# A change to a kernel

A Trainium2 kernel in raw Bass. Each change is traced through the code before it is run; then its result is given, and at the end why.

## The inputs

The reference program's inputs, by name, type and shape:

~~~text
x: float32 [6250, 256]
src: int32 [100000]
dst: int32 [100000]
L0_gnn_W_layer: float32 [256, 256]
L0_gnn_b_layer: float32 [256]
L0_gnn_w_a1: float32 [1, 256]
L0_gnn_b_a1: float32 [1]
L0_gnn_w_a2: float32 [1, 256]
L0_gnn_b_a2: float32 [1]
L0_mix_wq: float32 [256, 256]
L0_mix_bq: float32 [256]
L0_mix_wk: float32 [256, 256]
L0_mix_bk: float32 [256]
L0_mix_wv: float32 [256, 256]
L0_mix_bv: float32 [256]
L0_mix_wo: float32 [256, 256]
L0_mix_bo: float32 [256]
L0_ffn_W_fx: float32 [256, 512]
L0_ffn_b_fx: float32 [512]
L0_ffn_W_x: float32 [256, 512]
L0_ffn_b_x: float32 [512]
L0_ffn_W_slice: float32 [64, 64]
L0_ffn_b_slice: float32 [64]
L0_ffn_W_q: float32 [64, 64]
L0_ffn_W_k: float32 [64, 64]
L0_ffn_W_v: float32 [64, 64]
L0_ffn_W_out: float32 [512, 256]
L0_ffn_b_out: float32 [256]
L0_ffn_temperature: float32 [1, 8, 1, 1]
~~~

## The kernel

This version passes the check below. Parts that the changes do not touch are left out, as marked.

~~~python
from contextlib import ExitStack
import concourse.bass as bass
from concourse import mybir
F32 = mybir.dt.float32
I32 = mybir.dt.int32
BF16 = mybir.dt.bfloat16
U8 = mybir.dt.uint8
ALU = mybir.AluOpType
ACT = mybir.ActivationFunctionType
AX = mybir.AxisListType.X
N = 6250
D = 256
E = 100000
R = 125
T = N // R
DC = D // 128
EP = 125
EJ = E // EP
TW = D + 2
Q = 17
CH = Q * 128
ITEMS = T + E // CH + 1
U = 3
TAIL = T % U or U
ITEMS += (TAIL - ITEMS) % U
MIN_ROUNDS, MAX_ROUNDS = (T - TAIL) // U, (ITEMS - TAIL) // U
NOBODY = 200
CHUNKS = (0, 80, 240, 480, EJ)
CW = max(hi - lo for lo, hi in zip(CHUNKS, CHUNKS[1:]))
H = 5
TA = 26
SB = 40
HEADS = 8
HD = D // HEADS
FH = 8
G = 64
INNER = FH * G
IC = INNER // 128
EPS = 1e-5
LN_EPS = 1e-5
NORM_EPS = 1e-6
SLICE_SCALE = G ** -0.5
class Arena:
    def __init__(self, tensor, start, end):
        self.tensor, self.at, self.end = tensor, start, end
    def take(self, partitions, *shape, dtype=F32):
        n = 1
        for s in shape:
            n *= s
        words = n if dtype in (F32, I32) else (n + 1) // 2 if dtype == BF16 else (n + 3) // 4
        assert self.at + words <= self.end, (self.at, words, self.end)
        ap = self.tensor[0:partitions, self.at:self.at + words]
        self.at += words
        if dtype != F32:
            ap = ap.bitcast(dtype)
        if len(shape) == 2:
            ap = ap.rearrange("p (a b) -> p a b", a=shape[0])
        if len(shape) == 3:
            ap = ap.rearrange("p (a b c) -> p a b c", a=shape[0], b=shape[1])
        return ap
def bass_gps(nc, x, src, dst, gnn_W, gnn_b, gnn_wa1, gnn_ba1, gnn_wa2, gnn_ba2,
# ... lines 62 to 64 left out
    with ctx:
        def sem(name):
            return ctx.enter_context(nc.semaphore(name))
        def row(v):
            return v.rearrange("(a d) -> a d", a=1)
        bank = [ctx.enter_context(nc.psum_tensor(f"bank{i}", [128, 512], F32)) for i in range(8)]
        X = ctx.enter_context(nc.sbuf_tensor("X", [R, T, D], F32))
        BIG_W = T * INNER
        REST_W = 14400
        big = ctx.enter_context(nc.sbuf_tensor("big", [128, BIG_W], F32))
        rest = ctx.enter_context(nc.sbuf_tensor("rest", [128, REST_W], F32))
        table = nc.dram_tensor("node_table", [N, TW], F32, kind="Internal").ap()
        slots = nc.dram_tensor("edge_slots", [(ITEMS) * CH, 2], I32, kind="Internal").ap()
# ... lines 78 to 80 left out
        iota_r = keep.take(128, 128)
# ... lines 82 to 86 left out
        WT = keep.take(128, DC, D)
# ... lines 88 to 90 left out
        with ExitStack() as _:
# ... lines 92 to 143 left out
            QT = b.take(128, DC, N)
            wq, wk, wv, wo = (b.take(128, DC, D) for _ in range(4))
            W = b.take(128, DC, D)
# ... lines 147 to 156 left out
            M = b.take(128, DC, D)
            B = b.take(128, DC, 128)
# ... lines 159 to 169 left out
            with nc.Block() as block:
                @block.sync
                def _(sp):
# ... lines 173 to 179 left out
                    for lo, hi in ((0, 112), (112, R)):
                        sp.dma_start(X[lo:hi], xv[lo:hi]).then_inc(x_in, 16)
                    def chunked(w):
                        return w.rearrange("(c p) n -> p c n", p=128)
                    def column(v):
                        return v.rearrange("(c p) -> p c", p=128)
# ... lines 186 to 239 left out
                def _(pe):
# ... lines 241 to 278 left out
                    def turn(t, u):
                        pe.wait_ge(xn_done, t + 1)
                        for c in range(DC):
                            mm = pe.transpose(bank[0][:, c * R:(c + 1) * R], xn[:, u, c * 128:(c + 1) * 128],
                                              ident[0:R, 0:R])
                        mm.then_inc(xnT_psum, 1)
                    def project(t, u, ahead):
                        pe.wait_ge(xnT_done, t + 1)
                        pe.wait_ge(av_done, 2 * t)
# ... lines 288 to 341 left out
                    def norms(t, u):
                        for c in range(DC):
                            mm = pe.matmul(bank[3 * u][:, c * R:(c + 1) * R], B[:, c, :], QT[:, c, bass.ds(t * R, R)],
                                           start=True, stop=True)
                        mm.then_inc(norm_psum, 1)
                    def mix(t):
                        pe.wait_ge(mixed, t)
                        pe.wait_ge(qn_done, t + 1)
                        for c in range(DC):
                            pe.matmul(bank[1][0:R, 0:D], qn[:, c, :], M[:, c, :], start=c == 0, stop=False)
                        pe.matmul(bank[1][0:R, 0:D], ones[0:1, 0:R], bo, start=False, stop=True).then_inc(mix_psum, 1)
                    norms(0, 0)
                    with pe.Fori(0, T // 2 - 1) as k:
# ... lines 355 to 368 left out
                def _(act):
# ... lines 370 to 378 left out
                    for c, (lo, hi) in enumerate(zip(CHUNKS[:-1], CHUNKS[1:-1])):
                        with act.Fori(0, T // H) as k:
                            for h in range(H):
                                t = H * k + h
                                act.wait_ge(scanned_s, c * T + t + 1)
                                act.copy(first[:, bass.ds(t, 1)], scanned[:, h, hi - lo - 1:hi - lo]).then_inc(carried, 1)
                    act.wait_ge(stats_done, 1)
                    act.activation(rstd, var, ACT.Sqrt).then_inc(std_done, 1)
                    def turned(t, u):
                        act.wait_ge(xnT_psum, t + 1)
                        act.copy(xnT[:, u].rearrange("p c r -> p (c r)"), bank[0][:, 0:DC * R]).then_inc(xnT_done, 1)
                    def k_and_q(t, u, ahead):
                        if ahead:
                            act.wait_ge(q_psum, t)
# ... lines 393 to 409 left out
                def _(dve):
                    n = [0]
                    def step(ins):
                        n[0] += 1
                        ins.then_inc(rk, 1)
                        dve.wait_ge(rk, n[0])
# ... lines 416 to 425 left out
                    dve.memset(signs[:, 0:1], float(EJ)).then_inc(to_count, 1)
                    dve.tensor_scalar(below, iota_r[0:EP, 0:TA], -1.0, -0.5, ALU.mult, ALU.add).then_inc(to_count, 1)
                    with dve.Fori(0, (T - TA) // 2) as k:
                        for half in range(2):
# ... lines 430 to 448 left out
                    for c, (lo, hi) in enumerate(zip(CHUNKS, CHUNKS[1:])):
                        w = hi - lo
                        tiles = tile_f[:, lo:hi]
                        if c:
                            dve.wait_ge(carried, c * T)
                        with dve.Fori(0, T // H) as k:
                            g = c * T + H * k
                            dve.wait_ge(picked, g)
                            for h in range(H):
                                dve.tensor_scalar(masks[:, h, 0:w], tiles, iota_r[0:EP, bass.ds(H * k + h, 1)], None,
                                                  ALU.is_equal).then_inc(masked, 1)
                            if hi < EJ:
                                dve.wait_ge(carried, g)
                            for h in range(H):
                                dve.wait_ge(masked, g + (h + 1))
                                dve.tensor_tensor_scan(scanned[:, h, 0:w], one_row[:, 0:w], masks[:, h, 0:w],
                                                       first[:, bass.ds(H * k + h, 1)], ALU.mult,
                                                       ALU.add).then_inc(scanned_s, 1)
                            for h in range(H):
# ... lines 468 to 471 left out
                        dve.wait_ge(chunk_psum, c + 1)
                        dve.tensor_copy(place[:, lo:hi], bank[4 + c % 2][0:EP, 0:w]
                                        ).then_inc(place_ready, w // (2 * SB))
                    step(dve.tensor_tensor(cmp, begun.unsqueeze(1).to_broadcast([EP, ITEMS, T]),
                                           iota2[0:EP].unsqueeze(2).to_broadcast([EP, ITEMS, T]), ALU.is_le))
                    step(dve.tensor_reduce(item_row, cmp, AX, ALU.add))
                    dve.memset(is_same[:, 0:1], 0.0).then_inc(flags, 1)
                    dve.memset(is_last[:, 0:1], 0.0).then_inc(flags, 1)
                    dve.memset(item_tile[:, 0:1], 0).then_inc(flags, 1)
                    dve.tensor_tensor(is_same[:, 1:ITEMS], item_row[:, 1:ITEMS], item_row[:, 0:ITEMS - 1],
                                      ALU.is_equal).then_inc(flags, 1)
                    dve.tensor_tensor(is_last[:, 1:ITEMS], item_row[:, 0:ITEMS - 1], item_row[:, 1:ITEMS],
                                      ALU.is_lt).then_inc(flags, 1)
# ... lines 485 to 518 left out
                    def normalise(t, u):
                        dve.tensor_scalar(xn[:, u, 0:D], X[:, t, :], rstd[:, bass.ds(t, 1)], shift[:, bass.ds(t, 1)],
                                          ALU.mult, ALU.add).then_inc(xn_done, 1)
# ... lines 522 to 540 left out
                    with dve.Fori(0, T // 2 - 1) as k:
                        for u in range(2):
                            t = 2 * k + u
                            dve.wait_ge(table_out[1 - u], 16 * k + (16 if u else 0))
                            dve.wait_ge(kx_psum, t)
                            normalise(t + 1, 1 - u)
# ... lines 547 to 568 left out
                    def inverses(t, u):
                        dve.wait_ge(norm_psum, t + 1)
                        dve.wait_ge(qn_done, t)
                        dve.tensor_scalar(qr.rearrange("p c r -> p (c r)"), bank[3 * u][:, 0:DC * R], NORM_EPS, None,
                                          ALU.add).then_inc(norm_eps, 1)
                        dve.wait_ge(norm_eps, t + 1)
                        dve.reciprocal(qr, qr).then_inc(norm_inv, 1)
                    def divide(t):
                        dve.wait_ge(norm_inv, t + 1)
                        dve.tensor_tensor(qn, QT[:, :, bass.ds(t * R, R)], qr, ALU.mult).then_inc(qn_done, 1)
                    def add(t):
                        dve.wait_ge(mix_psum, t + 1)
                        dve.tensor_tensor(X[:, t, :], X[:, t, :], bank[1][0:R, 0:D], ALU.add).then_inc(mixed, 1)
# ... lines 582 to 600 left out
        WL = a.take(128, DC, INNER)
        bL = a.take(R, INNER)
        after_stats = a.at
        with ExitStack() as _:
            b = Arena(big, 0, BIG_W)
            Gt = b.take(128, U, Q * TW)
            V = b.take(128, U, Q, R)
            own_T = b.take(R, Q * 128, dtype=BF16)
            item = a.take(128, U, Q * 2, dtype=I32)
            score, local = a.take(128, U, Q), a.take(128, U, Q)
            most = a.take(128, R)
            WxT, Wx = a.take(G, FH, D), a.take(128, DC, INNER)
            Wsl, bx, bsl, temp = a.take(G, G), a.take(G, FH), a.take(128, G), a.take(128, FH)
            fw_in, fw_psum, fw_done = sem("fw_in"), sem("fw_psum"), sem("fw_done")
            old, new, zn, zo, mo, fade, keepf = (a.take(R, 1) for _ in range(7))
            base = a.take(R, T)
            cm = a.take(R, 2)
            left = a.take(R, 2)
            parts = a.take(R, 3, 2, dtype=BF16)
            ident16 = a.take(128, 128, dtype=BF16)
            cm_e = a.take(128, Q, 2)
            z, weight = a.take(128, Q), a.take(128, Q)
            AGG = a.take(R, D + 1)
            An, AnT, flagT = a.take(R, D + 1), a.take(128, DC, R), a.take(1, R)
            sinv = a.take(R, 1)
            GROUPS = [range(g, min(g + 4, Q)) for g in range(0, Q, 4)]
            NG = len(GROUPS)
            PARTS = [range(8), range(8, Q)]
            assert NG == 5
            bT, bMost, bCM, bAgg, bAnT, bOut = (0, 1, 2), 3, 4, 5, 7, 6
            item_in, half_gathered, rest_gathered, half_used, used = ([sem(f"{n}{u}") for u in range(U)] for n in (
                "item_in", "half_gathered", "rest_gathered", "half_used", "used"))
            (s_set, s_score, s_v, s_most, s_mostT, s_small, s_fade, s_turned, s_cm, s_cme, s_z, s_exp, s_w, s_agg, s_an,
             s_anT, s_anTc, s_out, s_x, s_stat, s_fin) = (sem(n) for n in (
                 "set_up", "scored", "v_built", "most_done", "most_turned", "small_step", "fade_done", "own_turned",
                 "cm_psum", "cm_copied", "z_step", "exp_done", "w_built", "agg_step", "an_step", "anT_psum", "anT_copied",
                 "out_psum", "x_added", "stat_done", "final_step"))
            v_turned, marked, s_temp = sem("v_turned"), sem("marked"), sem("temp_step")
            mark = a.take(1, 1)
            SM, SZ, SA = 13, 4, 3
            with nc.Block() as block:
                @block.sync
                def _(sp):
                    with nc.allow_non_contiguous_dma(reason="columns of small vectors"):
                        sp.dma_start(Wx, W_x.rearrange("(c p) n -> p c n", p=128)).then_inc(fw_in, 16)
                        sp.dma_start(Wsl, W_slice).then_inc(fw_in, 16)
                        sp.dma_start(bx, b_x.rearrange("(h j) -> j h", h=FH)).then_inc(fw_in, 16)
                        sp.dma_start(bsl, row(b_slice).to_broadcast([128, G])).then_inc(fw_in, 16)
                        sp.dma_start(temp, temperature.rearrange("a h b c -> (a b c) h").to_broadcast([128, FH])
                                     ).then_inc(fw_in, 16)
                    more = sp.value_load(rounds, min_val=MIN_ROUNDS, max_val=MAX_ROUNDS)
                    view = slots.rearrange("(c p q) w -> c p (q w)", p=128, q=Q)
                    def load(i, u):
                        sp.wait_ge(s_score, 3 * i)
                        sp.dma_start(item[:, u, :], view[bass.ds(i, 1)].rearrange("c p f -> (c p) f")
                                     ).then_inc(item_in[u], 16)
                    with sp.Fori(0, more) as k:
                        for u in range(U):
                            load(U * k + u, u)
                    for u in range(TAIL):
                        load(U * more + u, u)
                @block.gpsimd
                def _(pool):
                    more = pool.value_load(rounds, min_val=MIN_ROUNDS, max_val=MAX_ROUNDS)
                    def gather(k, u):
                        for part, (freed, gathered) in enumerate(((half_used, half_gathered), (used, rest_gathered))):
                            pool.wait_ge(freed[u], k + 1)
                            pool.wait_ge(marked, 2 * (U * k + u) + part)
                            pool.tensor_tensor(mark, iota_r[0:1, 0:1], iota_r[0:1, 0:1], ALU.add).then_inc(marked, 1)
                            if part == 0:
                                pool.wait_ge(item_in[u], 16)
                                pool.sem_clear(item_in[u])
                            for q in PARTS[part]:
                                pool.indirect_dma_start(
                                    Gt[:, u, q * TW:(q + 1) * TW], None, table,
# ... lines 676 to 683 left out
                def _(pe):
# ... lines 685 to 697 left out
                    for h in range(FH):
                        mm = pe.matmul(bank[6][:, h * G:(h + 1) * G], bx[:, h:h + 1].to_broadcast([G, 128]), Wsl,
                                       start=True, stop=True)
                    mm.then_inc(fw_psum, 1)
                    pe.wait_ge(fw_done, 8)
                    bank16 = [bank[i][0:R, 0:256].bitcast(BF16) for i in bT]
                    def upper(ap):
                        return ap.bitcast(BF16).rearrange("p (r w) -> p r w", w=2)[:, :, 1]
                    pe.wait_ge(s_set, 4)
                    def turn(i, u):
                        free = [NG * i + NG - 1, NG * i + NG, NG * i + NG, NG * i + NG + 1, NG * i + NG + 2]
                        for g, qs in enumerate(GROUPS):
                            pe.wait_ge(s_turned, free[g])
                            pe.wait_ge(s_v, Q * i + (qs[-1] + 1))
                            for j, q in enumerate(qs):
                                mm = pe.transpose(bank16[g % 3][:, j * 128:(j + 1) * 128], upper(V[:, u, q, :]), ident16)
                            mm.then_inc(v_turned, 1)
                    def turn_largest(i):
                        pe.wait_ge(s_most, i + 1)
                        pe.transpose(bank[bMost][0:R, 0:128], most, ident).then_inc(s_mostT, 1)
                    def spread(i):
                        pe.wait_ge(s_turned, NG * i + 2 * NG)
                        pe.wait_ge(s_small, SM * i + SM)
                        pe.wait_ge(s_cme, i)
                        for q in range(Q):
                            mm = pe.matmul(bank[bCM][:, 6 * q:6 * q + 6], own_T[:, q * 128:(q + 1) * 128],
                                           parts.rearrange("p s w -> p (s w)"), start=True, stop=True)
                        mm.then_inc(s_cm, 1)
                    def into_x(i):
                        pe.wait_ge(s_an, SA * i + SA)
                        pe.wait_ge(s_anTc, 2 * i)
                        for c in range(DC):
                            pe.transpose(bank[bAnT][:, c * R:(c + 1) * R], An[:, c * 128:(c + 1) * 128], ident[0:R, 0:R])
                        pe.transpose(bank[bAnT][0:1, 256:256 + R], An[:, D:D + 1], ident[0:R, 0:R]).then_inc(s_anT, 1)
                    def out_x(i):
                        pe.wait_ge(s_anTc, 2 * i + 2)
                        pe.wait_ge(s_x, i)
                        for c in range(DC):
                            pe.matmul(bank[bOut][0:R, 0:D], AnT[:, c, :], WT[:, c, :], start=c == 0, stop=False)
                        pe.matmul(bank[bOut][0:R, 0:D], flagT, gb_row, start=False, stop=True).then_inc(s_out, 1)
                    def sum_edges(i, u, groups):
                        for qs in groups:
                            pe.wait_ge(s_w, Q * (i + 1) + (qs[-1] + 1))
                            for q in qs:
                                mm = pe.matmul(bank[bAgg][0:R, 0:D + 1], V[:, u, q, :],
                                               Gt[:, u, q * TW:q * TW + D + 1], start=q == 0, stop=q == Q - 1)
                            if qs[-1] == PARTS[0][-1]:
                                mm.then_inc(half_used[u], 1)
                            if qs[-1] == Q - 1:
                                mm.then_inc(used[u], 1)
                    def step(i, u, ahead):
                        spread(i)
                        if ahead:
                            turn(i + 1, (u + 1) % U)
                        into_x(i)
                        out_x(i)
                        if ahead:
                            turn_largest(i + 1)
                        sum_edges(i, u, GROUPS)
# ... lines 757 to 767 left out
                def _(act):
                    more = act.value_load(rounds, min_val=MIN_ROUNDS, max_val=MAX_ROUNDS)
                    def turned(i):
                        act.wait_ge(s_cm, i)
                        for g, qs in enumerate(GROUPS):
                            w = 128 * len(qs)
                            act.wait_ge(v_turned, NG * i + (g + 1))
                            act.activation(own_T[:, g * 512:g * 512 + w], bank[bT[g % 3]][0:R, 0:256].bitcast(BF16)[:, 0:w],
                                           ACT.Sign).then_inc(s_turned, 1)
                    def turn_sums(i):
                        act.wait_ge(s_anT, i + 1)
                        act.wait_ge(s_out, i)
                        act.copy(AnT.rearrange("p c r -> p (c r)"), bank[bAnT][:, 0:DC * R]).then_inc(s_anTc, 1)
                        act.copy(flagT, bank[bAnT][0:1, 256:256 + R]).then_inc(s_anTc, 1)
                    def step(i, u, ahead):
                        act.wait_ge(s_small, SM * i + SM)
                        act.activation(fade, mo, ACT.Exp).then_inc(s_fade, 1)
                        if ahead:
                            turned(i + 1)
                        turn_sums(i)
                        act.wait_ge(s_z, SZ * i + SZ)
                        act.activation(weight, z, ACT.Exp).then_inc(s_exp, 1)
                    turned(0)
                    with act.Fori(0, more) as k:
# ... lines 792 to 797 left out
                def _(dve):
# ... lines 799 to 805 left out
                    dve.memset(Gt[:, U - 1], 0.0).then_inc(s_set, 1)
                    dve.memset(z, 0.0).then_inc(s_w, Q)
                    dve.memset(cm_e, 0.0).then_inc(s_set, 1)
                    dve.memset(AGG, 0.0).then_inc(s_fin, 1)
# ... lines 810 to 822 left out
                    dve.wait_ge(fw_psum, 2)
                    def heads(p):
                        return temp[0:p].unsqueeze(2).to_broadcast([p, FH, G])
                    def split(ap):
                        return ap.rearrange("p (h g) -> p h g", h=FH)
                    for c in range(DC):
                        dve.tensor_tensor(split(WL[:, c, :]), split(bank[4 + c][:, :]), heads(128), ALU.mult).then_inc(fw_done, 1)
                    dve.tensor_tensor(split(bL), split(bank[6][0:R, :]), bsl[0:R].unsqueeze(1).to_broadcast([R, FH, G]),
                                      ALU.add).then_inc(fw_done, 1)
                    dve.wait_ge(fw_done, 7)
                    dve.tensor_tensor(split(bL), split(bL), heads(R), ALU.mult).then_inc(fw_done, 1)
                    dve.wait_ge(fw_done, 8)
                    def add_sums(i, done, count):
                        dve.wait_ge(done, count)
                        dve.scalar_tensor_tensor(AGG, AGG, keepf, bank[bAgg][0:R, 0:D + 1], ALU.mult,
                                                 ALU.add).then_inc(s_an, 1)
                        dve.wait_ge(s_an, SA * i + 1)
                        dve.tensor_scalar(sinv, AGG[:, D:D + 1], 1e-30, None, ALU.max).then_inc(s_agg, 1)
                        dve.wait_ge(s_agg, i + 1)
                        dve.reciprocal(sinv, sinv).then_inc(s_an, 1)
                        dve.wait_ge(s_an, SA * i + 2)
                        dve.wait_ge(s_anT, i)
                        dve.tensor_scalar(An, AGG, sinv, None, ALU.mult).then_inc(s_an, 1)
                    def add_x(i):
                        tile = dve.value_load(item_tile[0:1, bass.ds(i, 1)], min_val=0, max_val=T - 1)
                        dve.wait_ge(s_out, i + 1)
                        dve.scalar_tensor_tensor(X[:, tile, :], bank[bOut][0:R, 0:D], is_last[:, bass.ds(i, 1)],
                                                 X[:, tile, :], ALU.mult, ALU.add).then_inc(s_x, 1)
                        dve.wait_ge(s_x, i + 1)
                        dve.bn_stats(stats2[:, tile, :], X[:, tile, :]).then_inc(s_stat, 1)
                    def build(i, u, k):
                        rows = Gt[:, u, :].rearrange("p (q w) -> p q w", q=Q)
                        for part, gathered in enumerate((half_gathered, rest_gathered)):
                            lo, hi = PARTS[part][0], PARTS[part][-1] + 1
                            dve.wait_ge(gathered[u], 16 * (hi - lo) * (k + 1))
                            dve.tensor_scalar(score[:, u, lo:hi], rows[:, lo:hi, D + 1], a2min, None,
                                              ALU.subtract).then_inc(s_score, 1)
                            if part == 0:
                                dve.tensor_copy(local[:, u, :], item[:, u, :].rearrange("p (q w) -> p q w", w=2)[:, :, 1]
                                                ).then_inc(s_score, 1)
                            dve.wait_ge(s_score, 3 * (i + U - 1) + 2 + part)
                            for q in PARTS[part]:
                                dve.tensor_scalar(V[:, u, q, :], iota_r[:, 0:R], local[:, u, q:q + 1],
                                                  score[:, u, q:q + 1], ALU.is_equal, ALU.mult).then_inc(s_v, 1)
                    def largest(i, u):
                        dve.wait_ge(s_v, Q * i + Q)
                        dve.wait_ge(s_mostT, i)
                        dve.tensor_reduce(most, V[:, u].rearrange("p q r -> p r q"), AX, ALU.max).then_inc(s_most, 1)
                    def maxima(i):
                        def small(j, ins):
                            ins.then_inc(s_small, 1)
                            dve.wait_ge(s_small, SM * i + j)
                        tile = dve.value_load(item_tile[0:1, bass.ds(i + 1, 1)], min_val=0, max_val=T - 1)
                        own = base[:, bass.ds(tile, 1)]
                        dve.wait_ge(s_fade, i)
                        dve.wait_ge(s_cm, i)
                        small(1, dve.tensor_tensor(old, new, is_same[:, bass.ds(i, 1)], ALU.mult))
                        dve.wait_ge(s_mostT, i + 1)
                        small(2, dve.tensor_reduce(new, bank[bMost][0:R, 0:128], AX, ALU.max))
                        small(3, dve.tensor_tensor(new, new, old, ALU.max))
                        dve.tensor_tensor(zo, own, old, ALU.add).then_inc(s_small, 1)
                        small(5, dve.tensor_tensor(zn, own, new, ALU.add))
                        dve.tensor_scalar(cm[:, 0:1], own, 0.0, None, ALU.add).then_inc(s_small, 1)
                        dve.scalar_tensor_tensor(mo, zo, 0.01, zo, ALU.mult, ALU.max).then_inc(s_small, 1)
                        small(8, dve.scalar_tensor_tensor(cm[:, 1:2], zn, 0.01, zn, ALU.mult, ALU.max))
                        dve.tensor_tensor(mo, mo, cm[:, 1:2], ALU.subtract).then_inc(s_small, 1)
                        small(10, dve.tensor_copy(parts[:, 0, :], cm))
                        small(11, dve.tensor_tensor(left, cm, parts[:, 0, :], ALU.subtract))
                        small(12, dve.tensor_copy(parts[:, 1, :], left))
                        dve.tensor_tensor(parts[:, 2, :], left, parts[:, 1, :], ALU.subtract).then_inc(s_small, 1)
                    def exponents(i, u):
                        dve.wait_ge(s_cm, i + 1)
                        dve.tensor_reduce(cm_e, bank[bCM][:, 0:6 * Q].rearrange("p (q s w) -> p q w s", q=Q, s=3), AX,
                                          ALU.add).then_inc(s_cme, 1)
                        dve.wait_ge(s_cme, i + 1)
                        dve.tensor_tensor(z, cm_e[:, :, 0], score[:, u, :], ALU.add).then_inc(s_z, 1)
                        dve.wait_ge(s_z, SZ * i + 1)
                        dve.scalar_tensor_tensor(z, z, 0.01, z, ALU.mult, ALU.max).then_inc(s_z, 1)
                        dve.wait_ge(s_z, SZ * i + 2)
                        dve.tensor_tensor(z, z, cm_e[:, :, 1], ALU.subtract).then_inc(s_z, 1)
                        dve.wait_ge(s_z, SZ * i + 3)
                        dve.tensor_scalar(z, z, 0.0, None, ALU.min).then_inc(s_z, 1)
                    def weigh(i, u):
                        dve.wait_ge(s_exp, i + 1)
                        for q in range(Q):
                            dve.tensor_scalar(V[:, u, q, :], iota_r[:, 0:R], local[:, u, q:q + 1], weight[:, q:q + 1],
                                              ALU.is_equal, ALU.mult).then_inc(s_w, 1)
                    def step(i, u, k, ahead):
                        maxima(i)
                        if ahead:
                            build(i + 1, (u + 1) % U, k + 1 if u == U - 1 else k)
                        add_sums(i, used[(u - 1) % U], k + 1 if u == 0 else k + 2)
                        exponents(i, u)
                        if ahead:
                            largest(i + 1, (u + 1) % U)
                        dve.wait_ge(s_fade, i + 1)
                        dve.tensor_tensor(keepf, fade, is_same[:, bass.ds(i, 1)], ALU.mult).then_inc(s_fin, 1)
                        weigh(i, u)
                        add_x(i)
                    build(0, 0, 0)
                    largest(0, 0)
                    with dve.Fori(0, more) as k:
                        for u in range(U):
                            step(U * k + u, u, k, True)
                    for u in range(TAIL):
                        step(U * more + u, u, more, u < TAIL - 1)
                    add_sums(U * more + TAIL, used[TAIL - 1], more + 2)
                    add_x(U * more + TAIL)
        a = Arena(rest, after_stats, REST_W)
        M2 = a.take(128, IC, D)
        mean, rstd, shift = a.take(R, T), a.take(R, T), a.take(R, T)
        after_m2 = a.at
        FB, FU = 4, 8
        SW = big[0:R, 0:T * INNER].rearrange("p (t n) -> p t n", t=T)
        with ExitStack() as _:
            var = a.take(R, T)
            y, yT = a.take(R, FU, D + 1), a.take(128, 2, DC, R)
            L = a.take(R, FB, INNER)
            top, tot, inv = a.take(R, 2, FH), a.take(R, 2, FH), a.take(R, 2, FH)
            zero_row = a.take(1, 512)
            fs = sem("fs")
            sq_in, sq_done = sem("sq_in"), sem("sq_done")
            y_done, yT_psum, yT_done, l_psum, l_done = (sem(n) for n in ("y_done", "yT_psum", "yT_done", "l_psum", "l_done"))
            l_top, l_sub, l_exp, l_tot, l_inv, sw_done, sum_psum = (sem(n) for n in (
                "l_top", "l_sub", "l_exp", "l_tot", "l_inv", "sw_done", "sum_psum"))
            zeros, sw_kept = sem("zeros"), sem("sw_kept")
            with nc.Block() as block:
                @block.tensor
                def _(pe):
                    pe.wait_ge(zeros, 3)
                    for c in range(IC):
                        pe.matmul(bank[4 + c][:, 0:D + 1], zero_row[:, 0:128], zero_row[:, 0:D + 1], start=True,
                                  stop=False, skip_group_check=True)
                    def turn(t, u):
                        pe.wait_ge(y_done, t + 1)
                        for c in range(DC):
                            mm = pe.transpose(bank[3 * (u % 2)][:, c * R:(c + 1) * R], y[:, u, c * 128:(c + 1) * 128],
                                              ident[0:R, 0:R])
                        mm.then_inc(yT_psum, 1)
                    def logits(t, u):
                        pe.wait_ge(yT_done, t + 1)
                        for c in range(DC):
                            mm = pe.matmul(bank[1 + u % 2][0:R, :], yT[:, u % 2, c, :], WL[:, c, :], start=c == 0,
                                           stop=c == DC - 1)
                        mm.then_inc(l_psum, 1)
                    def sums(t, u):
                        pe.wait_ge(sw_done, t + 2)
                        for c in range(IC):
                            mm = pe.matmul(bank[4 + c][:, 0:D + 1], L[:, u % FB, c * 128:(c + 1) * 128], y[:, u, :],
                                           start=False, stop=False, skip_group_check=True)
                        mm.then_inc(sum_psum, 1)
                    def step(t, u, ahead):
                        if ahead:
                            pe.wait_ge(yT_done, t + 1)
                            turn(t + 2, (u + 2) % FU)
                        sums(t - 1, (u - 1) % FU)
                        if ahead:
                            pe.wait_ge(l_done, t + 1)
                            logits(t + 2, (u + 2) % FU)
# ... lines 982 to 987 left out
                    for t in range(T - 2, T):
                        step(t, t % FU, False)
                    sums(T - 1, (T - 1) % FU)
                    for c in range(IC):
                        mm = pe.matmul(bank[4 + c][:, 0:D + 1], zero_row[:, 0:128], zero_row[:, 0:D + 1], start=False,
                                       stop=True, skip_group_check=True)
                    mm.then_inc(sum_psum, 1)
# ... lines 995 to 999 left out
                    def turned(t, u):
                        act.wait_ge(yT_psum, t + 1)
                        act.copy(yT[:, u % 2].rearrange("p c r -> p (c r)"), bank[3 * (u % 2)][:, 0:DC * R]
                                 ).then_inc(yT_done, 1)
                    def exp(t, u):
                        act.wait_ge(l_sub, t + 1)
                        act.activation(L[:, u], L[:, u], ACT.Exp).then_inc(l_exp, 1)
# ... lines 1007 to 1017 left out
                def _(pool):
                    pool.memset(zero_row, 0.0).then_inc(zeros, 1)
                    pool.memset(L[:, FB - 1], 0.0).then_inc(zeros, 1)
                    pool.memset(y[:, FU - 1], 0.0).then_inc(zeros, 1)
                    def keep_sw(t, u):
                        pool.wait_ge(sw_done, t + 2)
                        pool.tensor_copy(SW[:, t, :], L[:, u]).then_inc(sw_kept, 1)
                    with pool.Fori(0, T // FB) as k:
                        for u in range(FB):
                            keep_sw(FB * k + u, u)
                    for t in range(T - T % FB, T):
                        keep_sw(t, t % FB)
                @block.vector
                def _(dve):
                    n = [0]
                    def step(ins):
                        n[0] += 1
                        ins.then_inc(fs, 1)
                        dve.wait_ge(fs, n[0])
# ... lines 1037 to 1053 left out
                    def split(ap):
                        return ap.rearrange("p (h g) -> p h g", h=FH)
                    dve.memset(inv, 0.0).then_inc(sw_done, 1)
                    dve.memset(tot, 0.0).then_inc(sw_kept, 2)
                    dve.wait_ge(sw_done, 1)
                    dve.wait_ge(sw_kept, 2)
                    def normalise(t, u):
                        dve.tensor_scalar(y[:, u, 0:D], X[:, t, :], rstd[:, bass.ds(t, 1)], shift[:, bass.ds(t, 1)],
                                          ALU.mult, ALU.add).then_inc(y_done, 1)
                    def biased(t, u):
                        dve.wait_ge(l_psum, t + 1)
                        dve.tensor_tensor(L[:, u], bank[1 + u % 2][0:R, :], bL, ALU.add).then_inc(l_done, 1)
                    def maxima(t, u):
                        dve.wait_ge(l_done, t + 1)
                        dve.tensor_reduce(top[:, u % 2], split(L[:, u]), AX, ALU.max).then_inc(l_top, 1)
                    def below(t, u):
                        dve.wait_ge(l_top, t + 1)
                        dve.tensor_tensor(split(L[:, u]), split(L[:, u]),
                                          top[:, u % 2].unsqueeze(2).to_broadcast([R, FH, G]),
                                          ALU.subtract).then_inc(l_sub, 1)
                    def totals(t, u):
                        dve.wait_ge(l_exp, t + 1)
                        dve.tensor_reduce(tot[:, u % 2], split(L[:, u]), AX, ALU.add).then_inc(l_tot, 1)
                    def inverse(t, u):
                        dve.wait_ge(l_tot, t + 1)
                        dve.reciprocal(inv[:, u % 2], tot[:, u % 2]).then_inc(l_inv, 1)
                    def divide(t, u):
                        dve.wait_ge(l_inv, t + 1)
                        dve.tensor_tensor(split(L[:, u]), split(L[:, u]),
                                          inv[:, u % 2].unsqueeze(2).to_broadcast([R, FH, G]),
                                          ALU.mult).then_inc(sw_done, 1)
                    for t in range(3):
# ... lines 1086 to 1088 left out
                    below(0, 0)
                    def soften(t, i, ahead=True, further=True):
                        u, v = i % FB, (i + 1) % FB
                        if ahead:
                            dve.wait_ge(sum_psum, t)
                            dve.wait_ge(sw_kept, t)
# ... lines 1095 to 1097 left out
                        totals(t, u)
                        if ahead:
                            maxima(t + 1, v)
                        inverse(t, u)
                        if ahead:
                            below(t + 1, v)
                        divide(t, u)
# ... lines 1105 to 1110 left out
        with ExitStack() as _:
# ... lines 1112 to 1120 left out
            P, PT = a.take(G, INNER), sT
# ... lines 1122 to 1127 left out
                def _(sp):
                    for to, of in ((Wfx, W_fx.rearrange("(c p) n -> p c n", p=128)), (bfx, row(b_fx)), (Wq, W_q), (Wk, W_k),
                                   (Wv, W_v), (Wo, W_out.rearrange("(h c) d -> c h d", h=FH))):
                        sp.dma_start(to, of).then_inc(aw_in, 16)
                def head(h, of=None):
                    return slice(h * G, (h + 1) * G)
# ... lines 1134 to 1173 left out
                def _(act):
                    act.wait_ge(ad, 12)
                    act.activation(P, P, ACT.Exp, scale=SLICE_SCALE).then_inc(ae, 1)
# ... lines 1177 to 1179 left out
                    def step(ins):
                        n[0] += 1
                        ins.then_inc(ad, 1)
                        dve.wait_ge(ad, n[0])
                    def split(ap_):
                        return ap_.rearrange("p (h g) -> p h g", h=FH)
# ... lines 1186 to 1222 left out
        with ExitStack() as _:
# ... lines 1224 to 1231 left out
            with nc.Block() as block:
                @block.sync
                def _(sp):
                    sp.dma_start(bout, row(b_out).to_broadcast([R, D])).then_inc(bo_in, 16)
                    with sp.Fori(0, T // 2) as k:
                        for u in range(2):
                            t = 2 * k + u
                            sp.wait_ge(o_done, t + 1)
                            sp.dma_start(out[bass.ds(t * R, R), :], res[:, u]).then_inc(o_out[u], 16)
                    for u in range(2):
                        sp.wait_ge(o_out[u], 16 * (T // 2))
                @block.gpsimd
                def _(pool):
                    for t in range(2):
                        pool.tensor_copy(sw_in[:, t], SW[:, t, :]).then_inc(sw_here, 1)
                    with pool.Fori(0, T // 2 - 1) as k:
                        for u in range(2):
                            t = 2 * k + u
                            pool.wait_ge(swT_psum, t + 1)
                            pool.tensor_copy(sw_in[:, u], SW[:, t + 2, :]).then_inc(sw_here, 1)
                @block.tensor
                def _(pe):
                    def turn(t, u):
                        pe.wait_ge(sw_here, t + 1)
                        for c in range(IC):
                            mm = pe.transpose(bank[u][:, c * R:(c + 1) * R], sw_in[:, u, c * 128:(c + 1) * 128],
                                              ident[0:R, 0:R])
                        mm.then_inc(swT_psum, 1)
                    def out_of(t, u):
                        pe.wait_ge(swT_done, t + 1)
                        for c in range(IC):
                            mm = pe.matmul(bank[2 + u][0:R, 0:D], swT[:, u, c, :], M2[:, c, :], start=c == 0,
                                           stop=c == IC - 1)
                        mm.then_inc(o_psum, 1)
                    turn(0, 0)
                    with pe.Fori(0, (T - 2) // FU) as k:
                        for i in range(FU):
                            t, u = FU * k + i, i % 2
                            pe.wait_ge(swT_done, t)
                            turn(t + 1, 1 - u)
                            pe.wait_ge(o_sum, FU * k + (i - 1) if i else FU * k)
                            out_of(t, u)
                    pe.wait_ge(swT_done, T - 2)
# ... lines 1275 to 1279 left out
                def _(act):
                    def turned(t, u):
                        act.wait_ge(swT_psum, t + 1)
                        act.copy(swT[:, u].rearrange("p c r -> p (c r)"), bank[u][:, 0:IC * R]).then_inc(swT_done, 1)
                    for t in range(2):
                        turned(t, t)
                    with act.Fori(0, T // 2 - 1) as k:
                        for u in range(2):
                            t = 2 * k + u
                            act.wait_ge(o_psum, t + 1)
                            turned(t + 2, u)
                @block.vector
                def _(dve):
                    dve.wait_ge(bo_in, 16)
                    with dve.Fori(0, T // 2) as k:
                        for u in range(2):
                            t = 2 * k + u
                            dve.wait_ge(o_out[u], 16 * k)
                            dve.wait_ge(o_psum, t + 1)
                            dve.tensor_tensor(res[:, u], X[:, t, :], bank[2 + u][0:R, 0:D], ALU.add).then_inc(o_sum, 1)
                            dve.wait_ge(o_sum, t + 1)
                            dve.tensor_tensor(res[:, u], res[:, u], bout, ALU.add).then_inc(o_done, 1)
_INS = ["x", "src", "dst", "L0_gnn_W_layer", "L0_gnn_b_layer", "L0_gnn_w_a1", "L0_gnn_b_a1", "L0_gnn_w_a2",
# ... lines 1303 to 1305 left out
def kernel(**inputs):
# ... lines 1307 to 1312 left out
    for name in _INS:
        a = _np.ascontiguousarray(inputs[name])
        arrays[f"in_{name}_dram"] = a
        args.append(nc.dram_tensor(f"in_{name}_dram", a.shape, _mybir.dt.from_np(a.dtype), kind="ExternalInput").ap())
    result = nc.dram_tensor("out_dram", (N, D), F32, kind="ExternalOutput").ap()
# ... lines 1318 to 1321 left out
~~~

## The check

Each version is built for the chip and then run in the instruction-level simulator with its race detector on. The run must end, and the outputs must be finite and agree with the reference within bounds. A version can fail by a data race, a semaphore race, a deadlock, NaN or inf, wrong values, a read of memory that it has not written, or a refusal by the build. The simulator fills memory that was never written with NaN and refuses most reads of bytes that still belong to an earlier tile.

## Change 1, to the kernel above

~~~diff
--- before.py
+++ after.py
@@ -636,6 +636,7 @@
                  "cm_psum", "cm_copied", "z_step", "exp_done", "w_built", "agg_step", "an_step", "anT_psum", "anT_copied",
                  "out_psum", "x_added", "stat_done", "final_step"))
             v_turned, marked, s_temp = sem("v_turned"), sem("marked"), sem("temp_step")
+            s_eq = sem("own_rows_marked")
             mark = a.take(1, 1)
             SM, SZ, SA = 13, 4, 3
             with nc.Block() as block:
@@ -850,6 +851,10 @@
                                                  X[:, tile, :], ALU.mult, ALU.add).then_inc(s_x, 1)
                         dve.wait_ge(s_x, i + 1)
                         dve.bn_stats(stats2[:, tile, :], X[:, tile, :]).then_inc(s_stat, 1)
+                    def own_rows(u, lo, hi):
+                        return dve.tensor_tensor(V[:, u, lo:hi, :], iota_r[:, 0:R].unsqueeze(1).to_broadcast([128, hi - lo, R]),
+                                                 local[:, u, lo:hi].unsqueeze(2).to_broadcast([128, hi - lo, R]),
+                                                 ALU.is_equal)
                     def build(i, u, k):
                         rows = Gt[:, u, :].rearrange("p (q w) -> p q w", q=Q)
                         for part, gathered in enumerate((half_gathered, rest_gathered)):
@@ -861,9 +866,11 @@
                                 dve.tensor_copy(local[:, u, :], item[:, u, :].rearrange("p (q w) -> p q w", w=2)[:, :, 1]
                                                 ).then_inc(s_score, 1)
                             dve.wait_ge(s_score, 3 * (i + U - 1) + 2 + part)
-                            for q in PARTS[part]:
-                                dve.tensor_scalar(V[:, u, q, :], iota_r[:, 0:R], local[:, u, q:q + 1],
-                                                  score[:, u, q:q + 1], ALU.is_equal, ALU.mult).then_inc(s_v, 1)
+                            own_rows(u, lo, hi).then_inc(s_eq, 1)
+                            dve.wait_ge(s_eq, 3 * i + part + 1)
+                            dve.tensor_tensor(V[:, u, lo:hi, :], V[:, u, lo:hi, :],
+                                              score[:, u, lo:hi].unsqueeze(2).to_broadcast([128, hi - lo, R]),
+                                              ALU.mult).then_inc(s_v, hi - lo)
                     def largest(i, u):
                         dve.wait_ge(s_v, Q * i + Q)
                         dve.wait_ge(s_mostT, i)
@@ -902,11 +909,15 @@
                         dve.tensor_tensor(z, z, cm_e[:, :, 1], ALU.subtract).then_inc(s_z, 1)
                         dve.wait_ge(s_z, SZ * i + 3)
                         dve.tensor_scalar(z, z, 0.0, None, ALU.min).then_inc(s_z, 1)
-                    def weigh(i, u):
+                    def weigh(i, u, ahead):
+                        own_rows(u, 0, Q).then_inc(s_eq, 1)
                         dve.wait_ge(s_exp, i + 1)
-                        for q in range(Q):
-                            dve.tensor_scalar(V[:, u, q, :], iota_r[:, 0:R], local[:, u, q:q + 1], weight[:, q:q + 1],
-                                              ALU.is_equal, ALU.mult).then_inc(s_w, 1)
+                        dve.wait_ge(s_eq, 3 * i + (6 if ahead else 3))
+                        for part in PARTS:
+                            lo, hi = part[0], part[-1] + 1
+                            dve.tensor_tensor(V[:, u, lo:hi, :], V[:, u, lo:hi, :],
+                                              weight[:, lo:hi].unsqueeze(2).to_broadcast([128, hi - lo, R]),
+                                              ALU.mult).then_inc(s_w, hi - lo)
                     def step(i, u, k, ahead):
                         maxima(i)
                         if ahead:
@@ -917,7 +928,7 @@
                             largest(i + 1, (u + 1) % U)
                         dve.wait_ge(s_fade, i + 1)
                         dve.tensor_tensor(keepf, fade, is_same[:, bass.ds(i, 1)], ALU.mult).then_inc(s_fin, 1)
-                        weigh(i, u)
+                        weigh(i, u, ahead)
                         add_x(i)
                     build(0, 0, 0)
                     largest(0, 0)
~~~

### Trace

1. The hunks, in order.
   - Hunk 1: a new semaphore `s_eq`, named "own_rows_marked".
   - Hunk 2: a helper `own_rows(u, lo, hi)`, a DVE `tensor_tensor` that writes `V[:, u, lo:hi, :]` from `iota_r` and `local`, both broadcast.
   - Hunk 3: in `build`, the eight or nine `tensor_scalar` per part become `own_rows` with one `s_eq` increment, a wait `3 * i + part + 1`, and an in-place multiply by `score` that adds `hi - lo` to `s_v`.
   - Hunk 4: `weigh(i, u, ahead)` issues `own_rows(u, 0, Q)` before the wait on `s_exp`, then waits `s_eq` for `3 * i + (6 if ahead else 3)`, then does two multiplies by `weight` that add 8 and 9 to `s_w`.
   - Hunk 5: `step` passes `ahead` to `weigh`.

2. Hunk 1. Are there enough semaphores? The Trainium skill's overview gives 256 per NeuronCore. This section names 3 + 15 + 21 + 3 = 42 and now 43. The other sections name more, partly in lines left out. One more is small growth and takes no SBUF.

3. Hunk 2, operands. For part 0, `V[:, u, 0:8, :]` is [128, 8, 125] fp32. `iota_r[:, 0:R].unsqueeze(1)` is broadcast over 8, and `local[:, u, 0:8].unsqueeze(2)` over 125. All shapes are [128, 8, 125], three dims each. For part 1, `hi - lo` is 9; for `weigh` it is 17. Both SBUF inputs start at partition 0, so the quadrant hang condition for two Vector inputs does not arise. `iota_r` and `local` are written under those names before use: `local` by the `tensor_copy` in part 0, closed by the wait `3 * (i + U - 1) + 2 + part`. For i = 0 that wait is 8. The start value should be 6, and its line is left out; `score` and `local` add two, giving 8.

4. Hunk 3, values. `is_equal` gives 1 or 0, then the multiply by `score` gives the old product. The in-place multiply reads what the previous DVE instruction wrote, and a same-engine read after write needs a semaphore; the `s_eq` wait stands there for that. What count does it need?

5. Count `s_eq` by hand. The only increments are one per part in `build` and one in `weigh`; the name is new, so no left-out line of the passing code touches it. The start is 0.
   - `build(0, 0, 0)`, part 0: the increment gives 1, the wait is `3*0 + 0 + 1` = 1, met.
   - Part 1: the increment gives 2, the wait is 2, met.
   - `largest(0, 0)` does not touch `s_eq`.
   - The first trip of `dve.Fori(0, more)` calls `step(0, 0, 0, True)`, which runs `maxima(0)` and then `build(1, 1, 0)`. `weigh(0)` stands later in the same step.
   - `build(1)`, part 0: the increment gives 3. The wait is `3*1 + 0 + 1` = 4.

6. Can anything supply the fourth increment? The next increments in program order are `build(1)` part 1 and then `weigh(0)`, all on the DVE behind this very wait. No other engine increments `s_eq`. The DVE therefore stands at 3 against 4 for ever.

7. Is the step certain to be reached with `ahead` true? T = 50, so `TAIL` = 50 % 3 = 2. `ITEMS` = 50 + 45 + 1 = 96, then + 2 = 98. `MIN_ROUNDS` = 16 and `MAX_ROUNDS` = 32, so the loop runs at least 16 trips and the first one always meets the wait.

8. Does something block or fail before that? `maxima(0)` waits on `s_fade` 0, `s_cm` 0 and `s_mostT` 1, and on its own `s_small` steps. `s_mostT` comes from `turn_largest(0)`, whose prologue call is in a left-out part of the PE body; it waits on `s_most` 1, from `largest(0, 0)`, which needs `s_v` >= 17. The start of `s_v` is 0 and the two multiplies add 8 + 9 = 17, so that is met. The gather for slot 1 waits on `used` values that hunk 3 does not alter. `build(1)` part 0 then waits `s_score` for 3*3 + 2 = 11; after `build(0)` the count is 9 (6 + 3), and two more give 11, met. The DVE reaches the `s_eq` wait.

9. Is there a race earlier, with the PE reading `V` between the mark and the multiply? `turn(0)` waits `s_v` for 4, 8, 12, 16 and 17. The first multiply lifts it from 0 to 8 at its completion, the second to 17. Group 0 and group 1 read q 0 to 7, which are finished at 8; the others wait for 17. The mark precedes the multiply by the `s_eq` wait. No reader sees half-made rows.

10. Steady-state count, for the other waits. Before `build(i + 1)` the builds have given 2(i + 1) and the weighs i, so 3i + 2. Part p of build number j = i + 1 completes at 3j + p, while the wait asks 3j + p + 1. Every build except number 0 is one too high. In `weigh(i)` with `ahead`, builds give 2(i + 2) and weighs i + 1, so 3i + 5 against a wait of 3i + 6: one too high as well. Without `ahead` the total is 2(i + 1) + i + 1 = 3i + 3, which agrees with the wait.

11. Hunk 4, early `own_rows(u, 0, Q)`. Could it overwrite `V[:, u]` while the PE still transposes it? `exponents(i, u)` waited for `s_cm` i + 1, which follows `spread(i)`, whose wait on `s_turned` NG*i + 2*NG follows all transposes of item i. `largest(i)`, another reader, is behind `s_mostT` i + 1, waited for in `maxima(i)`. The order is sound. `sum_edges` waits `s_w` for Q*(i + 1) + 4, 8, 12, 16, 17; the increments 8 and 9 reach these after the rows they cover, and `half_used` still follows q = 7. This part closes, though it is never reached.

12. Weighing. The one fault is the count in the `s_eq` wait of `build(1)`, part 0: 3 increments possible against 4 asked. It is independent of schedule and data. When the DVE stops, `s_v` stays at 17 and the PE cannot finish `turn(1)`. No data race, NaN or illegal operand shows on the way. Whether the build or the simulator notices it, the forecast is a deadlock.

Verdict before the run: it deadlocks (chance of passing: 2 in 100).

### Result

The version deadlocked.

~~~text
DeadlockException: Deadlock detected!
simulate(): machine quiescent with 14 timeline(s) still parked — deadlock:
  Core 0: DVE waits for an instruction of its own.
  The program has branches, so an instruction said to be still to come may never run.
  Core 0: DVE is stuck at I-3467 (EventSemaphore, just before kernel.py:871): own_rows_marked (Sem196) is 3 and must be >= 4. DVE I-3462 (TensorTensor, kernel.py:855) adds 1 on each pass of its loop, and DVE is stuck in that loop at I-3467; 12 more instructions would add to it.
  Core 0: ACT is stuck at I-3134 (Activation, kernel.py:776): v_turned (Sem193) is 5 and must be >= 6. PE I-2550 (Matmult, kernel.py:714) would add 1, but comes 3 instructions after I-2547, where PE is stuck; 19 more instructions would add to it.
  Core 0: PE is stuck at I-2547 (Matmult, kernel.py:714): v_built (Sem174) is 17 and must be >= 21. DVE I-3468 (TensorTensor, kernel.py:871) would add 8, but comes 1 instruction after I-3467, where DVE
~~~

## Trying a fix

Steps 5 and 10 found this: own_rows_marked stands at 3 against 4 in build(1), the wait just before kernel.py:871. Build 0 alone needs the extra 1; later builds need 3 * i + part, and weigh with ahead needs 3 * i + 5. A lower constant everywhere would leave build 0 unguarded.

~~~diff
--- before.py
+++ after.py
@@ -856,5 +856,5 @@
                                                  local[:, u, lo:hi].unsqueeze(2).to_broadcast([128, hi - lo, R]),
                                                  ALU.is_equal)
-                    def build(i, u, k):
+                    def build(i, u, k, first=False):
                         rows = Gt[:, u, :].rearrange("p (q w) -> p q w", q=Q)
                         for part, gathered in enumerate((half_gathered, rest_gathered)):
@@ -868,5 +868,5 @@
                             dve.wait_ge(s_score, 3 * (i + U - 1) + 2 + part)
                             own_rows(u, lo, hi).then_inc(s_eq, 1)
-                            dve.wait_ge(s_eq, 3 * i + part + 1)
+                            dve.wait_ge(s_eq, 3 * i + (part + 1 if first else part))
                             dve.tensor_tensor(V[:, u, lo:hi, :], V[:, u, lo:hi, :],
                                               score[:, u, lo:hi].unsqueeze(2).to_broadcast([128, hi - lo, R]),
@@ -913,5 +913,5 @@
                         own_rows(u, 0, Q).then_inc(s_eq, 1)
                         dve.wait_ge(s_exp, i + 1)
-                        dve.wait_ge(s_eq, 3 * i + (6 if ahead else 3))
+                        dve.wait_ge(s_eq, 3 * i + (5 if ahead else 3))
                         for part in PARTS:
                             lo, hi = part[0], part[-1] + 1
@@ -931,5 +931,5 @@
                         weigh(i, u, ahead)
                         add_x(i)
-                    build(0, 0, 0)
+                    build(0, 0, 0, True)
                     largest(0, 0)
                     with dve.Fori(0, more) as k:
~~~

Build 0 waits for 1 and 2, build 1 for 3 and 4, weigh(0) for 5, and each further item adds 3; the last weigh asks 3 * i + 3. Each wait equals the count after its own mark, so it can be met and guards the in-place multiply. No semaphore or space is added. The remaining risk is a second fault behind the deadlock, in the larger s_w increments or the early overwrite of V, but both orders appear closed. Chance of passing: 90 in 100.

The patched version passed the check.

The run confirms that the counts can be met and that the race detector finds no fault; the patched version was not run on a chip. The patch cures the fault: each wait equals the count just after its own mark. It gives up nothing of the change, since the early `own_rows(u, 0, Q)` and the wide multiplies stay. The new constant in `weigh` was not tested alone. No further printed place needs mending.

## Why change 1 failed

A wait in an engine's own stream can be met only by increments issued before it or by another engine, and `s_eq` has none from another engine. That is semaphore arithmetic in the code. Before the change one `tensor_scalar` compared and multiplied, so no mark was read back and no such wait was needed. A chip would hang too, since the Trainium skill's page on debugging hangs names unsatisfiable semaphore waits as a cause; not run there.

The trace in hindsight. The forecast was right, and by the real cause. Steps 5 and 6 decided it, and step 10 generalised the count; the constants of the patched version agree with it. Step 12 speaks of one fault, in `build(1)`, though step 10 had already found the wait in `weigh` with `ahead` one too high as well. Step 3 rested on a left-out start value of `s_score`, assumed to be 6, and step 8 on a left-out prologue call of `turn_largest(0)`; the DVE parked at the `s_eq` wait, so both were passed. The patched version settles in the simulator the doubts about the broadcast operands and the early `own_rows(u, 0, Q)` in `weigh`.

To carry over. When a new semaphore counts steps of a software-pipelined loop, list its increments in issue order for the prologue, the first trip and the tail. Where only the waiting engine increments the semaphore, check that each wait asks for no more than its start value plus the increments issued before the wait, and for no less than the count that includes the increment it has to see. Where another engine increments it too, count also those increments that can arrive without passing this wait.
